# A change to a kernel

A Trainium2 kernel in Tile. Each change is traced through the code before it is run; then its result is given, and at the end why.

## The inputs

From the reference program:

~~~python
kernel_name = 'mk_adaln_d1_jaxref_r4_0a29e5'
_drawn_inputs = setup_inputs
def setup_inputs(seed: int=0):
    np.random.seed(seed)
    _w = jnp.asarray
    def _L0_attn_setup():
        import jax, jax.numpy as jnp
        import numpy as np
        B, C, L = (64, 128, 1024)
        key = jax.random.key(seed)
        x = jax.random.normal(key, (B, C, L), dtype=jnp.float32)
        return {'x': x}
    _L0_attn_in = _L0_attn_setup()
    def _L0_ffn_setup():
        import jax, jax.numpy as jnp
        import numpy as np
        D_MODEL = 1024
        D_FF = 2752
        key = jax.random.key(seed)
        k1, k2, k3, k4 = jax.random.split(key, 4)
        x = jax.random.normal(k1, (2, 512, D_MODEL), dtype=jnp.float32)
        W_gate = jax.random.normal(k2, (D_FF, D_MODEL), dtype=jnp.float32) * D_MODEL ** (-0.5)
        W_up = jax.random.normal(k3, (D_FF, D_MODEL), dtype=jnp.float32) * D_MODEL ** (-0.5)
        W_down = jax.random.normal(k4, (D_MODEL, D_FF), dtype=jnp.float32) * D_FF ** (-0.5)
        return {'x': x, 'W_gate': W_gate, 'W_up': W_up, 'W_down': W_down}
    _L0_ffn_in = _L0_ffn_setup()
    _L0_c = _w((lambda *s: np.random.randn(*s).astype(np.float32) * 0.05)(2, 1024))
    _L0_wmod = _w((lambda *s: np.random.randn(*s).astype(np.float32) * 0.05)(1024, 6 * 1024) * 1024 ** (-0.5))
    _d = {'L0_attn_x': _L0_attn_in['x'], 'L0_ffn_W_gate': _L0_ffn_in['W_gate'], 'L0_ffn_W_up': _L0_ffn_in['W_up'], 'L0_ffn_W_down': _L0_ffn_in['W_down'], 'L0_c': _L0_c, 'L0_wmod': _L0_wmod}
    _x0 = _d['L0_attn_x']
    _d['L0_attn_x'] = jax.random.normal(jax.random.fold_in(jax.random.key(seed), 1), (2, 2048, 1024), dtype=_x0.dtype)
    del _x0
    return _d
def setup_inputs(seed=0):
    import zlib
    import numpy as np
    out = dict(_drawn_inputs(seed))
    spreads = {}
    factors = {}
    for name, (base, spread) in spreads.items():
        noise = np.random.default_rng([zlib.crc32(name.encode()), seed]).standard_normal(out[name].shape)
        drawn = base * np.exp(spread * noise) if base else spread * noise
        out[name] = jnp.asarray(drawn.astype(out[name].dtype))
    for name, factor in factors.items():
        out[name] = (out[name] * factor).astype(out[name].dtype)
    return out
~~~

## The kernel

This version passes the check below. Parts that the changes do not touch are left out, as marked.

~~~python
from contextlib import ExitStack
import concourse.bass as bass
import concourse.tile as tile
from concourse import bass_isa, mybir
from concourse._compat import with_exitstack
from concourse.masks import make_identity
F32 = mybir.dt.float32
F16 = mybir.dt.float16
I32 = mybir.dt.int32
AF = mybir.ActivationFunctionType
ALU = mybir.AluOpType
AX = mybir.AxisListType
PSUM = bass.MemoryType.PSUM
DRAM = bass.MemoryType.DRAM
P = 128
D = 1024
KB = D // P
NTOK = 2048
NCH = NTOK // P
FF = 2752
NF = FF // P
FT = FF - NF * P
NP = NF // 2
KD = 20
KH = KD // 2
TU = 256
NU = NTOK // TU
EPS = 1e-5
KSC = 4096.0
BF16 = mybir.dt.bfloat16
GU_STEPS = (("X", 1), ("Y", 6), ("Z", 5), ("X", 2), ("Y", 7), ("Z", 3), ("Y", 4))
DN_STEPS = (("X", 1), ("Z", 5), ("Y", 6), ("X", 2), ("Y", 7), ("Z", 3), ("Y", 4))
PARTS = ((0, 0), (0, 1), (1, 0))
@with_exitstack
def adaln_kernel(ctx, tc, x, xT, wgp, wg20, wgl, wd, wd20, wd21, wmod, cT, out, nunits=NU):
    nc = tc.nc
    V, S, G, T, Q = nc.vector, nc.scalar, nc.gpsimd, nc.tensor, nc.sync
    const = ctx.enter_context(tc.tile_pool(name="const", bufs=1))
    small = ctx.enter_context(tc.tile_pool(name="small", bufs=2))
    tmp = ctx.enter_context(tc.tile_pool(name="tmp", bufs=2))
    evp = ctx.enter_context(tc.tile_pool(name="evp", bufs=2))
    wp = ctx.enter_context(tc.tile_pool(name="wp", bufs=5))
    dr = ctx.enter_context(tc.tile_pool(name="dr", bufs=1, space=DRAM))
    ps = ctx.enter_context(tc.tile_pool(name="ps", bufs=2, space=PSUM))
    def ct(shape, name, dt=F32):
        return const.tile(shape, dt, tag=name, name=name)
    big = ct([P, 3, KB * 2 * TU], "big")
    hbt = ct([P, 8 * 4 * TU], "hbt")
    H = ct([P, NF + 1, 2, TU], "H")
    rot = ct([P, 2 * KH * TU], "rot")
    hp = ct([P, 2, 2, 2 * TU], "hp", F16)
    wt = ct([P, 2, 2, KB, P], "wt", F16)
    bct = ct([P, 2, 2, TU], "bct")
    hb = hbt.bitcast(F16).rearrange("p (o h k c) -> p o h k c", o=8, h=2, k=4)
    rot16 = rot.bitcast(F16).rearrange("p (s h k c) -> p s h k c", s=2, h=2, k=KH)
    zt = big[:, 2].rearrange("p (k n c) -> p k n c", k=KB, n=2)
    flat = lambda t: t.rearrange("p a b -> p (a b)")
    def xtile(u):
        return big[:, u % 2].rearrange("p (k n c) -> p k n c", k=KB, n=2)
    ident = ct([P, P], "ident")
    make_identity(nc, ident)
    ones = ct([P, P], "ones")
# ... lines 63 to 65 left out
    def pow2_tail(pe, s, inv):
        r = small.tile([P, 1], F32, tag="p2r", name="p2r")
        V.reciprocal(r, pe)
        V.tensor_single_scalar(s, r, KSC, ALU.mult)
        V.tensor_single_scalar(inv, pe, 1.0 / KSC, ALU.mult)
    def pow2_from_sumsq(col, s, inv):
        a = small.tile([P, 1], F32, tag="p2a", name="p2a")
        G.partition_all_reduce(a, col, P, bass_isa.ReduceOp.max)
        b = small.tile([P, 1], F32, tag="p2b", name="p2b")
        V.tensor_single_scalar(b, a, 1e-30, ALU.max)
        c = small.tile([P, 1], I32, tag="p2c", name="p2c")
        V.tensor_scalar(c, b.bitcast(I32), 1, 0x7F800000, ALU.logical_shift_right, ALU.bitwise_and)
        d = small.tile([P, 1], I32, tag="p2d", name="p2d")
        V.tensor_single_scalar(d, c, 0x20000000, ALU.add)
        pow2_tail(d.bitcast(F32), s, inv)
    def sumsq(src, col):
        n = src.shape[-1] * (src.shape[-2] if src.ndim > 2 else 1)
        j = evp.tile([P, D], BF16, tag="junk", name="junk", bufs=1)
        p = src.shape[0]
        jv = j[0:p, 0:n]
        if src.ndim > 2:
            jv = jv.rearrange("p (a b) -> p a b", a=src.shape[1])
        S.activation(jv, src, AF.Square, accum_out=col)
    def rsqrt(dst, v, shape, pool, tag):
        s = pool.tile(shape, F32, tag=tag, name=tag + "s")
        S.activation(s, v, AF.Sqrt, bias=epst)
        n = shape[-1]
        for o in range(0, n, P):
            V.reciprocal(dst[:, o:min(n, o + P)], s[:, o:min(n, o + P)])
        V.scalar_tensor_tensor(s, v, EPS, dst, ALU.add, ALU.mult)
        V.tensor_tensor(s, s, dst, ALU.mult)
        V.tensor_scalar(s, s, -0.5, 1.5, ALU.mult, ALU.add)
        V.tensor_tensor(dst, dst, s, ALU.mult)
    def split(dst_hi, dst_lo, src, s, on_pool=False):
        if on_pool:
            G.tensor_scalar(dst_hi, src, s, 0.0, ALU.mult, ALU.add)
        else:
            S.activation(dst_hi, src, AF.Copy, scale=s)
        V.scalar_tensor_tensor(dst_lo, src, s, dst_hi, ALU.mult, ALU.subtract)
    csT = ct([P, KB, 2], "csT")
    Q.dma_start(csT, cT)
    S.activation(csT, csT, AF.Silu)
    nwm = [0]
    def mod_section(j):
        pm = [ps.tile([P, 512], F32, tag="Z", name=f"pm{j}_{h}") for h in range(2)]
        for kk in range(KB // 2):
            o = 4 * (nwm[0] % 5)
            nwm[0] += 1
            wm = H[:, o:o + 4].rearrange("p (k a) n c -> p k (a n c)", k=2)
            Q.dma_start(wm, wmod[2 * kk * P:(2 * kk + 2) * P, j * D:(j + 1) * D].rearrange("(k p) e -> p k e", p=P))
            for i in range(2):
                k = 2 * kk + i
                for h in range(2):
                    T.matmul(pm[h][0:2, :], csT[:, k, :], wm[:, i, h * 512:(h + 1) * 512],
                             start=k == 0, stop=k == KB - 1)
        row = [evp.tile([P, 512], F32, tag="ev", name=f"row{j}_{h}", bufs=3) for h in range(2)]
        for h in range(2):
            S.copy(row[h][0:2], pm[h][0:2, :])
        pt = ps.tile([P, KB, 2], F32, tag="X", name=f"pt{j}")
        for k in range(KB):
            T.transpose(pt[:, k, :], row[k // 4][0:2, (k % 4) * P:(k % 4 + 1) * P], ident[0:2, 0:2])
        m = ct([P, KB, 2], f"mod{j}")
        V.tensor_copy(m, pt)
        return m
    def gate(g):
        sg = small.tile([P, KB, 2], F32, tag="sg", name="sg")
        V.tensor_scalar(sg, g, 0.0, None, ALU.is_ge)
        V.tensor_scalar(sg, sg, 2.0, -1.0, ALU.mult, ALU.add)
        ab = small.tile([P, KB, 2], F32, tag="ab", name="ab")
        V.tensor_scalar(ab.bitcast(I32), g.bitcast(I32), 0x7FFFFFFF, None, ALU.bitwise_and)
        V.tensor_single_scalar(ab, ab, 0.25, ALU.max)
        V.tensor_tensor(g, ab, sg, ALU.mult)
    NG = NCH // 4
    mom0 = ct([P, KB, NG, 6], "mom0")
    s1 = ct([P, KB, NG], "s1")
    z11 = ct([P, KB, NG], "z11")
    z01 = ct([P, KB, NG], "z01")
    xnat = [v.rearrange("p (c e) -> p c e", c=4)
            for v in (hbt[:, 0:4 * D], hbt[:, 4 * D:8 * D], big[:, 1], rot[:, 0:4 * D])]
    stat = [dr.tile([2, 2, 4 * P], F32, tag=f"stat{g}", name=f"stat{g}") for g in range(NG)]
    mods = {}
    def load_group(g):
        xg = [xnat[2 * (g % 2) + n] for n in range(2)]
        for c in range(0, 4, 2):
            for n in range(2):
                t0 = (4 * g + c) * P
                Q.dma_start(xg[n][:, c:c + 2], x[n, t0:t0 + 2 * P, :].rearrange("(c p) e -> p c e", p=P))
        xgs[g] = xg
    xgs = {}
    def stats(g):
        xg = xgs[g]
        tok = small.tile([P, 2, 2, 4], F32, tag="tok", name="tok")
        for c0 in range(0, 4, 2):
            cc = slice(c0, c0 + 2)
            vv = small.tile([P, 2, 2], F32, tag="vv", name="vv")
            mv = small.tile([P, 2, 2], F32, tag="mv", name="mv")
            sm = small.tile([P, 2], F32, tag="sm", name="sm")
            for c in range(2):
                junk = evp.tile([P, D], BF16, tag="junk", name="junk", bufs=1)
                S.activation(junk, xg[1][:, c0 + c, :], AF.Copy, accum_out=sm[:, c:c + 1])
                st = small.tile([P, 2, 6], F32, tag="bst", name="bst")
                for h in range(2):
                    V.bn_stats(out=st[:, h, :], in_=xg[0][:, c0 + c, h * 512:(h + 1) * 512])
                V.bn_aggr(out=mv[:, c, :], in_=st)
            V.tensor_single_scalar(tok[:, 1, 1, cc], sm, -1.0 / D, ALU.mult)
            for c in range(2):
                junk = evp.tile([P, D], BF16, tag="junk", name="junk", bufs=1)
                S.activation(junk, xg[1][:, c0 + c, :], AF.Square, bias=tok[:, 1, 1, c0 + c:c0 + c + 1],
                             accum_out=sm[:, c:c + 1])
            V.tensor_single_scalar(tok[:, 1, 0, cc], mv[:, :, 0], -1.0, ALU.mult)
            V.tensor_copy(vv[:, 0], mv[:, :, 1])
            V.tensor_single_scalar(vv[:, 1], sm, 1.0 / D, ALU.mult)
            rg = small.tile([P, 4], F32, tag="rg", name="rg")
            rsqrt(rg, vv.rearrange("p n c -> p (n c)"), [P, 4], small, "rq")
            V.tensor_copy(tok[:, 0, :, cc], rg.rearrange("p (n c) -> p n c", n=2))
            for c in range(c0, c0 + 2):
                for n in range(2):
                    G.tensor_scalar(xg[n][:, c, :], xg[n][:, c, :], tok[:, 1, n, c:c + 1], tok[:, 0, n, c:c + 1],
                                    ALU.add, ALU.mult)
        p16 = ps.tile([P, P], F32, tag="st", name="p16")
        T.transpose(p16[0:16, :], tok.rearrange("p w n c -> p (w n c)"), ident)
        rows = evp.tile([P, 512], F32, tag="ev", name="rows", bufs=3)[0:16, 0:P]
        V.tensor_copy(rows, p16[0:16, :])
        Q.dma_start(stat[g].rearrange("w n (c p) -> (w n c) p", p=P), rows)
    def moments(g):
        xg = xgs[g]
        for k in range(KB):
            pz = [ps.tile([P, 512], F32, tag="XY"[n], name=f"pz{n}") for n in range(2)]
            for n in range(2):
                for c in range(4):
                    T.transpose(pz[n][:, c * P:(c + 1) * P], xg[n][:, c, k * P:(k + 1) * P], ident)
            V.bn_stats(out=mom0[:, k, g, :], in_=pz[0])
            z1 = evp.tile([P, 512], F32, tag="e1", name="z1")
            S.activation(z1, pz[1], AF.Copy, accum_out=s1[:, k, g:g + 1])
            sumsq(z1, z11[:, k, g:g + 1])
            pr = evp.tile([P, 512], F32, tag="sil", name="pr")
            V.tensor_tensor_reduce(pr, pz[0], z1, 1.0, 0.0, ALU.mult, ALU.add, accum_out=z01[:, k, g:g + 1])
# ... lines 203 to 206 left out
    inv_wd = ct([P, 5], "inv_wd")
    dgu = {(p, i): dr.tile([P, 2 * min(2, NF - 2 * p) * 4 * P], F16, tag=f"dgu{p}_{i}", name=f"dgu{p}_{i}")
           for p in range(NP + 1) for i in range(1, 8)}
    dgl = dr.tile([P, 2 * KB * P], F16, tag="dgl", name="dgl")
    dwd = {(m, i): dr.tile([P, 2 * KH * P], F16, tag=f"dwd{m}_{i}", name=f"dwd{m}_{i}")
           for m in range(4) for i in range(1, 8)}
    def wtile(n, name):
        return wp.tile([P, 2 * KH * P], F16, tag="w", name=name)[:, 0:n]
    def gu_src(p):
        return wgp[p] if p < NP else wg20
    ORDER = [i for _, i in GU_STEPS]
    PLAIN = {1: 0, 2: 1, 4: 3}
    AHEAD0, AHEAD1 = 3, 4
    def scale_of(sq, s, inv):
        c = small.tile([P, 1], F32, tag="sqc", name="sqc")
        V.tensor_reduce(c, sq, AX.X, ALU.max)
        pow2_from_sumsq(c, s, inv)
    def combine(q, i):
        a11, a12, a21, a22 = q
        if i == 6:
            G.tensor_tensor(a21, a11, a21, ALU.subtract)
            G.tensor_tensor(a22, a22, a21, ALU.subtract)
        if i == 5:
            G.tensor_tensor(a11, a22, a11, ALU.add)
        if i == 3:
            G.tensor_tensor(a12, a12, a22, ALU.subtract)
        return {3: a12, 5: a11, 6: a22, 7: a21}[i]
    class Pair:
        def __init__(self, p, slots):
            self.p, self.n = p, min(2, NF - 2 * p) * 4 * P
            self.q = [t[:, 0:self.n] for t in slots]
            self.s = s_gu[:, p:p + 1]
            self.sq = small.tile([P, 4], F32, tag="sqp", name="sqp", bufs=3)
            self.w = {}
        def load(self):
            for i in (0, 2, 3, 1):
                Q.dma_start(self.q[i], gu_src(self.p)[:, i])
        def sums(self, i):
            sumsq(self.q[i], self.sq[:, i:i + 1])
        def scale(self):
            scale_of(self.sq, self.s, inv_gu[:, self.p:self.p + 1])
            V.tensor_scalar(inv_f[:, self.p:self.p + 1], inv_gu[:, self.p:self.p + 1], mods["inv_h"], None, ALU.mult)
        def block(self, i):
            w = self.w[i] = wtile(2 * self.n, "wq")
            split(w[:, 0:self.n], w[:, self.n:], self.q[i], self.s, on_pool=i % 2 == 1)
            if i != 2:
                Q.dma_start(dgu[self.p, (1, 2, 0, 4)[i]], w)
        def operand(self, i):
            w = self.w[i] = wtile(2 * self.n, "wo")
            if i in PLAIN:
                Q.dma_start(w, dgu[self.p, i])
            else:
                split(w[:, 0:self.n], w[:, self.n:], combine(self.q, i), self.s)
                Q.dma_start(dgu[self.p, i], w)
    WDX, WDW = 2, 4
    P1, S1_ = 3, 2
    def four(base):
        return [base[:, i * D:(i + 1) * D] for i in range(4)]
    def ring(p):
        hpf = hp.rearrange("p a b c -> p (a b c)").bitcast(F32)
        at = lambda j: rot[:, j % 6 * D:(j % 6 + 1) * D] if j % 6 < 5 else hpf
        return [at(4 * p + j) for j in (0, 3, 1, 2)]
    def prep_wd():
        n = KH * P
        h = n // 2
        q = [rot[:, i * n:(i + 1) * n] for i in range(4)]
        wf = wt.rearrange("p a b c d -> p (a b c d)")
        place = [wf[:, i * n:(i + 1) * n] for i in range(3)] + [hp.rearrange("p a b c -> p (a b c)")[:, 0:n]]
        nh = 0
        for m in range(4):
            for i in range(4):
                Q.dma_start(q[i], wd[m][:, i])
            for _ in range(WDW):
                yield
            sq = small.tile([P, 8], F32, tag="sqd", name="sqd")
            for i in range(4):
                for g in range(2):
                    sumsq(q[i][:, g * h:(g + 1) * h], sq[:, 2 * i + g:2 * i + g + 1])
                if i % 2:
                    yield
            scale_of(sq, s_wd, inv_wd[:, m:m + 1])
            for i in (4, 1, 2, 6, 5, 7, 3):
                src = q[PLAIN[i]] if i in PLAIN else combine(q, i)
                for g in range(2):
                    w = place[nh % 4]
                    nh += 1
                    split(w[:, 0:h], w[:, h:n], src[:, g * h:(g + 1) * h], s_wd)
                    Q.dma_start(dwd[m, i][:, g * n:(g + 1) * n], w)
                yield
        r, r1 = rot[:, 0:D], rot[:, D:2 * D]
        V.memset(r1, 0.0)
        Q.dma_start(r, wd20)
        Q.dma_start(r1[0:FT], wd21)
        sq = small.tile([P, 2], F32, tag="sqt", name="sqt")
        for i, rr in enumerate((r, r1)):
            sumsq(rr, sq[:, i:i + 1])
        scale_of(sq, s_wd, inv_wd[:, 4:5])
        for i, rr in enumerate((r, r1)):
            ww = wt[:, i].rearrange("p h m c -> p h (m c)")
            split(ww[:, 0], ww[:, 1], rr, s_wd)
        yield
    def prep_left_over():
        r = zt.rearrange("p k n c -> p (k n c)")[:, 0:D]
        Q.dma_start(r, wgl)
        w = wtile(2 * D, "wl0")
        sq = small.tile([P, 1], F32, tag="sq1", name="sq1")
        sumsq(r, sq)
        s = small.tile([P, 1], F32, tag="swl", name="swl")
        pow2_from_sumsq(sq, s, inv_gu[:, NP + 1:NP + 2])
        V.tensor_scalar(inv_f[:, NP + 1:NP + 2], inv_gu[:, NP + 1:NP + 2], mods["inv_h"], None, ALU.mult)
        split(w[:, 0:D], w[:, D:], r, s)
        Q.dma_start(dgl, w)
        return w
    def mod_b():
        sb = mod_section(3)
        cb = mod_section(4)
        gb = mod_section(5)
        gate(gb)
        b1 = ct([P, KB, 2], "b1")
        V.tensor_single_scalar(b1, cb, 1.0, ALU.add)
        mx = small.tile([P, 2], F32, tag="mx", name="mx")
        V.tensor_reduce(mx[:, 0:1], b1.rearrange("p k n -> p (k n)"), AX.X, ALU.max, apply_absolute_value=True)
        V.tensor_reduce(mx[:, 1:2], sb.rearrange("p k n -> p (k n)"), AX.X, ALU.max, apply_absolute_value=True)
        V.scalar_tensor_tensor(mx[:, 0:1], mx[:, 0:1], 33.0, mx[:, 1:2], ALU.mult, ALU.add)
        ma = small.tile([P, 1], F32, tag="ma", name="ma")
        G.partition_all_reduce(ma, mx[:, 0:1], P, bass_isa.ReduceOp.max)
        V.tensor_single_scalar(ma, ma, 1e-15, ALU.max)
        pe = small.tile([P, 1], F32, tag="mpe", name="mpe")
        V.tensor_scalar(pe.bitcast(I32), ma.bitcast(I32), 0x7F800000, None, ALU.bitwise_and)
        sh = ct([P, 1], "sh")
        inv_h = ct([P, 1], "inv_h")
        pow2_tail(pe, sh, inv_h)
        V.tensor_scalar(b1, b1, sh, None, ALU.mult)
        V.tensor_scalar(sb, sb, sh, None, ALU.mult)
        mods.update(b1=b1, sb=sb, gb=gb, inv_h=inv_h)
    alpha = ct([P, 2, 2, KB], "alpha")
    beta = ct([P, 2, KB], "beta")
    def prep(u):
        xt, z = xtile(u), zt
        Q.dma_start(xt.rearrange("p k n c -> p (k n c)"), xT[u])
        Q.dma_start(bct, stat[u // 2][:, :, u % 2 * TU:(u % 2 + 1) * TU].partition_broadcast(P))
        E = V
        nb = [bct[:, i].rearrange("p n c -> p (n c)") for i in range(2)]
        f3 = lambda t: t.rearrange("p k n c -> p k (n c)")
        zf, xf = f3(z), f3(xt)
        for q in range(0, KB, 2):
            for k in range(q, q + 2):
                V.tensor_tensor(zf[:, k], xf[:, k], nb[1], ALU.add)
                V.tensor_tensor(zf[:, k], zf[:, k], nb[0], ALU.mult)
            yield
        new_acc = lambda: tmp.tile([P, 2 * TU], F32, tag="acc", name="acc", bufs=1)
        def total(acc):
            pm = ps.tile([P, 2 * TU], F32, tag="st", name="pst")
            T.matmul(pm, ones, acc, start=True, stop=True)
            return pm
        acc = new_acc()
        for q in range(KB):
            o = tmp.tile([P, 2, TU], F32, tag="o", name="o", bufs=3)
            for n in range(2):
                S.activation(o[:, n], z[:, q, 0], AF.Identity, scale=alpha[:, n, 0, q:q + 1], bias=beta[:, n, q:q + 1])
                V.scalar_tensor_tensor(o[:, n], z[:, q, 1], alpha[:, n, 1, q:q + 1], o[:, n], ALU.mult, ALU.add)
            E.tensor_tensor(xt[:, q], xt[:, q], o, ALU.add)
            if q:
                E.tensor_tensor(acc, xf[:, 0] if q == 1 else acc, xf[:, q], ALU.add)
            yield
        pm = total(acc)
        mean = tmp.tile([P, 2 * TU], F32, tag="r2", name="mean")
        S.copy(mean, pm)
        yield
        acc = new_acc()
        for q in range(KB):
            V.tensor_tensor(zf[:, q], xf[:, q], mean, ALU.subtract)
            if q == 0:
                S.activation(acc, zf[:, q], AF.Square)
            else:
                sq = tmp.tile([P, 2 * TU], F32, tag="o", name="sq", bufs=3)
                S.activation(sq, zf[:, q], AF.Square)
                E.tensor_tensor(acc, acc, sq, ALU.add)
            if q % 2:
                yield
        pv = total(acc)
        r2 = tmp.tile([P, 2 * TU], F32, tag="r2", name="r2")
        rsqrt(r2, pv, [P, 2 * TU], tmp, "r2")
        yield
        r2 = r2.rearrange("p (n c) -> p n c", n=2)
        for n in range(2):
            for q in range(KB):
                V.scalar_tensor_tensor(z[:, q, n], z[:, q, n], mods["b1"][:, q, n:n + 1], r2[:, n],
                                       ALU.mult, ALU.mult)
                S.activation(z[:, q, n], z[:, q, n], AF.Identity, bias=mods["sb"][:, q, n:n + 1])
                if q % 2:
                    yield
    def right_gu():
        b11, b12, b21, b22 = (zt[:, 4 * i:4 * i + 4, n] for i in range(2) for n in range(2))
        def op(i, src):
            S.copy(hb[:, i, 0], src)
            V.tensor_tensor(hb[:, i, 1], src, hb[:, i, 0], ALU.subtract)
        op(1, b11)
        V.tensor_tensor(b11, b12, b11, ALU.subtract)
        yield
        op(5, b11)
        V.tensor_tensor(b11, b22, b11, ALU.subtract)
        yield
        op(6, b11)
        op(2, b21)
        yield
        V.tensor_tensor(b21, b21, b11, ALU.subtract)
        op(0, b12)
        V.tensor_tensor(b12, b22, b12, ALU.subtract)
        yield
        op(7, b12)
        op(3, b22)
        yield
        op(4, b21)
        yield
    hb0 = hbt[:, 0:KB * 2 * TU].bitcast(F16).rearrange("p (h k c) -> p h k c", h=2, k=KB)
    def right_gu_plain():
        zf = zt.rearrange("p k n c -> p k (n c)")
        for k in range(0, KB, 2):
            kk = slice(k, k + 2)
            S.copy(hb0[:, 0, kk], zf[:, kk])
            V.tensor_tensor(hb0[:, 1, kk], zf[:, kk], hb0[:, 0, kk], ALU.subtract)
    def gu_plain(p, tick, asq):
        nf = min(2, NF - 2 * p)
        inv = inv_f[:, p:p + 1]
        pt = {(m, f): ps.tile([P, 2, TU], F32, tag="XYZ"[(4 * p + 2 * m + f) % 3], name=f"g{m}{f}")
              for m in range(2) for f in range(nf)}
        for i in range(4):
            m, kh = i // 2, i % 2
            w = pairs[p].w.pop(i).rearrange("p (h f k c) -> p h f k c", h=2, f=nf, k=4)
            for f in range(nf):
                for k in range(4):
                    for j, (wa, ha) in enumerate(PARTS):
                        T.matmul(pt[m, f].rearrange("p n c -> p (n c)"), w[:, wa, f, k], hb0[:, ha, 4 * kh + k],
                                 start=kh == 0 and k == 0 and j == 0, stop=kh == 1 and k == 3 and j == 2)
            if kh:
                for f in range(nf):
                    if m == 0:
                        sil = evp.tile([P, 2, TU], F32, tag="ev", name="silp", bufs=3)
                        S.activation(sil, pt[m, f], AF.Silu, scale=inv)
                        pt["s", f] = sil
                    else:
                        V.scalar_tensor_tensor(H[:, 2 * p + f], pt[m, f], inv, pt["s", f], ALU.mult, ALU.mult)
            tick(i)
        sumsq(H[:, 2 * p:2 * p + nf].rearrange("p f n c -> p (f n c)"), asq[:, p:p + 1])
    def run_gen(g):
        return next(g, 0) != 0
    gbw = ct([P, KB, 2], "gbw")
    gbt = ct([P, KB, 2], "gbt")
    def gu_pair(u, p, ws, asq, tick):
        nf = min(2, NF - 2 * p)
        acc = {a: ps.tile([P, 2, TU], F32, tag=a, name=f"p{a}") for a in "XYZ"}
        pt = {a: acc[a][:, 0:nf] for a in "XYZ"}
        inv = inv_f[:, p:p + 1]
        et = lambda tag, **kw: evp.tile([P, 2, TU], F32, tag=tag, name=tag, **kw)[:, 0:nf]
# ... lines 462 to 487 left out
                V.tensor_tensor(u2, pt["Z"], u2, ALU.add)
# ... lines 489 to 497 left out
    def gu_left_over(u, w, asq):
        pl = ps.tile([P, 2, TU], F32, tag="X", name="pl")
# ... lines 500 to 508 left out
        sl = evp.tile([P, 2, TU], F32, tag="sil", name="sil")
        up = evp.tile([P, 2, TU], F32, tag="ev", name="up", bufs=3)
# ... lines 511 to 515 left out
    def unit(u, side, nxt):
        xt = xtile(u)
        asq = small.tile([P, NP + 2], F32, tag="asq", name="asq")
        sc = [small.tile([P, 1], F32, tag=f"sA{i}", name=f"sA{i}") for i in range(2)]
        iv = [small.tile([P, 1], F32, tag=f"iA{i}", name=f"iA{i}") for i in range(2)]
        def close_scale(i, lo, hi):
            c = small.tile([P, 1], F32, tag="cm", name="cm")
            V.tensor_reduce(c, asq[:, lo:hi], AX.X, ALU.max)
            pow2_from_sumsq(c, sc[i], iv[i])
        hq = {(i, n): H[:, KH * i:KH * (i + 1), n] for i in range(2) for n in range(2)}
        b11, b12, b21, b22 = hq[0, 0], hq[0, 1], hq[1, 0], hq[1, 1]
        CH = ((0, 4), (4, 7), (7, 10))
        def right_dn(si):
            i = DN_STEPS[si][1]
            dst = rot16[:, si % 2]
            for lo, hi in CH:
                c = lambda t: t[:, lo:hi]
                if i == 5:
                    G.tensor_tensor(c(b11), c(b12), c(b11), ALU.subtract)
                if i == 6:
                    G.tensor_tensor(c(b11), c(b22), c(b11), ALU.subtract)
                if i == 7:
                    G.tensor_tensor(c(b12), c(b22), c(b12), ALU.subtract)
                if i == 4:
                    G.tensor_tensor(c(b21), c(b21), c(b11), ALU.subtract)
                src = c({1: b11, 5: b11, 6: b11, 2: b21, 7: b12, 3: b22, 4: b21}[i])
                split(dst[:, 0, lo:hi], dst[:, 1, lo:hi], src, sc[0])
        wd_gen = prep_wd()
        over = []
        for p in range(NP + 1):
            if u == 0:
                def tick(i):
                    build0(4 * p + i + 1 + AHEAD0)
                    if p + 2 <= NP and i == 3 - AHEAD0:
                        pairs[p + 2] = Pair(p + 2, four(big[:, 1 + p % 2]))
                        pairs[p + 2].load()
                    if p + 2 <= NP:
                        if 0 < i < 3:
                            pairs[p + 2].sums(2 * i - 2)
                            pairs[p + 2].sums(2 * i - 1)
                        if i == 3:
                            pairs[p + 2].scale()
                    if p:
                        run_gen(wd_gen)
                        if i % WDX == 0:
                            run_gen(wd_gen)
                    if p == NP:
                        if i == 0:
                            over.append(prep_left_over())
                        run_gen(side)
                gu_plain(p, tick, asq)
            elif u == 1:
                def tick(si):
                    build1(7 * p + si + 1 + AHEAD1)
                    if si == 0 and p + 1 <= NP:
                        pairs[p + 1] = Pair(p + 1, ring(p + 1))
                        pairs[p + 1].load()
                    if p >= P1 and si % S1_ == 0:
                        run_gen(side)
                gu_pair(u, p, pairs[p].w.pop, asq, tick)
            else:
                def ws(i):
                    n = 2 * min(2, NF - 2 * p) * 4 * P
                    w = wtile(n, f"w{p}_{i}")
                    Q.dma_start(w, dgu[p, i])
                    return w
                def tick(si):
                    if si % 3 == 0:
                        run_gen(side)
# ... lines 585 to 587 left out
        if u == 0:
            for _ in wd_gen:
                pass
            w = over[0]
        else:
            w = wtile(2 * D, "wl")
            Q.dma_start(w, dgl)
        right_dn(0)
        gu_left_over(u, w, asq)
        close_scale(1, NP, NP + 2)
        if u == 0:
            for m in range(KB):
                V.tensor_scalar(gbw[:, m], mods["gb"][:, m], inv_wd[:, m % 4:m % 4 + 1], None, ALU.mult)
            V.tensor_scalar(gbt, mods["gb"], inv_wd[:, 4:5], None, ALU.mult)
        cA = small.tile([P, KB, 2], F32, tag="cA", name="cA")
        cB = small.tile([P, KB, 2], F32, tag="cB", name="cB")
        V.tensor_scalar(cA, gbw, iv[0], None, ALU.mult)
        V.tensor_scalar(cB, gbt, iv[1], None, ALU.mult)
        acc = {(a, h): ps.tile([P, 2, TU], F32, tag=a, name=f"d{a}{h}") for a in "XYZ" for h in range(2)}
        def add_to(a, h, j, m, n):
            V.scalar_tensor_tensor(xt[:, m, n], acc[a, h][:, j], cA[:, m, n:n + 1], xt[:, m, n], ALU.mult, ALU.add)
        TO = {0: ("12", "21", "22"), 1: ("22",), 2: ("12",), 3: ("11",), 4: ("22",), 5: ("12",), 6: ("21",)}
        seen = set()
        for si, (a, i) in enumerate(DN_STEPS):
            if si + 1 < 7:
                right_dn(si + 1)
            else:
                for f in range(2):
                    n = FT if f else P
                    split(hp[0:n, f, 0], hp[0:n, f, 1], H[0:n, KD + f].rearrange("p n c -> p (n c)"), sc[1][0:n])
            for mm in range(4):
                h, j = mm // 2, mm % 2
                w = wtile(2 * KH * P, f"wd{i}_{mm}")
                Q.dma_start(w, dwd[mm, i])
                w = w.rearrange("p (g h k c) -> p g h k c", g=2, h=2, k=KH // 2)
                for k in range(KH):
                    for jj, (wa, ha) in enumerate(PARTS):
                        T.matmul(acc[a, h][:, j], w[:, k // 5, wa, k % 5], rot16[:, si % 2, ha, k], start=(a, h) not in seen,
                                 stop=k == KH - 1 and jj == 2, skip_group_check=True)
                        seen.add((a, h))
            for h in range(2):
                for to in TO[si]:
                    for j in range(2):
                        add_to(a, h, j, 2 * h + j + 4 * (to[0] == "2"), int(to[1] == "2"))
            if nxt is not None:
                if si < 4:
                    for _ in range(4):
                        run_gen(side)
                if si == 3:
                    for _ in side:
                        pass
                if si >= 4:
                    run_gen(nxt)
                    run_gen(nxt)
        if u == 0 and nxt is not None:
            pairs[0] = Pair(0, ring(0))
            pairs[0].load()
            for i in range(AHEAD1 + 1):
                build1(i)
        for m in range(KB):
            pB = ps.tile([P, 2 * TU], F32, tag="XZ"[m % 2], name="pB")
            for i in range(6):
                k, (wa, ha) = i // 3, PARTS[i % 3]
                n = FT if k else P
                T.matmul(pB, wt[0:n, k, wa, m, :], hp[0:n, k, ha, :], start=i == 0, stop=i == 5)
            for n in range(2):
                V.scalar_tensor_tensor(xt[:, m, n], pB[:, n * TU:(n + 1) * TU], cB[:, m, n:n + 1], xt[:, m, n],
                                       ALU.mult, ALU.add)
            if m % 2:
                Q.dma_start(out[u][:, m - 1:m + 1], xt[:, m - 1:m + 1].rearrange("p m n c -> p m (n c)"))
    def build0(g):
        if g // 4 <= NP:
            pairs[g // 4].block(g % 4)
    def build1(g):
        if g // 7 <= NP:
            pairs[g // 7].operand(ORDER[g % 7])
    pairs = {0: Pair(0, four(big[:, 1]))}
    mods[0] = mod_section(0)
    load_group(0)
    load_group(1)
    stats(0)
    g0 = prep(0)
    stats(1)
    moments(0)
    load_group(2)
    mods[1] = mod_section(1)
    stats(2)
    moments(1)
    load_group(3)
    stats(3)
    moments(2)
    for _ in range(4):
        next(g0)
    moments(3)
    mods[2] = mod_section(2)
    pairs[0].load()
    for i in range(4):
        pairs[0].sums(i)
    sa, ca, ga = mods[0], mods[1], mods[2]
    nk = lambda t: t.rearrange("p k n -> p n k")
    bn = lambda t: nk(t).unsqueeze(2).broadcast_to([P, 2, 2, KB])
# ... lines 689 to 691 left out
    V.tensor_single_scalar(a1, ca, 1.0, ALU.add)
    gate(ga)
    aa = nmk("aa")
    V.tensor_tensor(aa, bn(a1), bm(a1), ALU.mult)
# ... lines 696 to 704 left out
    for k in range(KB):
        V.bn_aggr(out=mv0[:, k, :], in_=mom0[:, k])
    V.tensor_single_scalar(Sz[:, :, 0], mv0[:, :, 0], float(NTOK), ALU.mult)
    V.tensor_tensor(Zz[:, 0, 0], mv0[:, :, 0], mv0[:, :, 0], ALU.mult)
# ... lines 709 to 723 left out
    V.tensor_tensor(mx, Zz[:, :, 0], Zz[:, :, 1], ALU.max)
    V.tensor_tensor(Zz, Zz, over_m(mx), ALU.subtract)
    S.activation(Zz, Zz, AF.Exp, scale=float(NTOK) ** -0.5)
    V.tensor_tensor(mx, Zz[:, :, 0], Zz[:, :, 1], ALU.add)
    V.reciprocal(mx, mx)
    V.tensor_tensor(Zz, Zz, over_m(mx), ALU.mult)
    V.tensor_tensor(Zz, Zz, eye, ALU.add)
    V.tensor_tensor(Zz, Zz, bn(ga), ALU.mult)
    V.tensor_tensor(alpha, Zz, bm(a1), ALU.mult)
    V.tensor_tensor(us, Zz, bm(sa), ALU.mult)
    V.tensor_tensor(beta, us[:, :, 0], us[:, :, 1], ALU.add)
    pairs[1] = Pair(1, four(rot))
    pairs[1].load()
    mod_b()
    pairs[0].scale()
    for i in range(AHEAD0 + 1):
        build0(i)
    for _ in g0:
        pass
    right_gu_plain()
    for i in range(4):
        pairs[1].sums(i)
    pairs[1].scale()
    for u in range(nunits):
        last = u + 1 == nunits
        unit(u, iter(()) if last else prep(u + 1), None if last else right_gu())
def layouts(L0_attn_x, L0_ffn_W_gate, L0_ffn_W_up, L0_ffn_W_down, L0_c, L0_wmod):
    import numpy as np
    A = np.ascontiguousarray
    x = A(L0_attn_x)
    n = NF * P
    gate = np.asarray(L0_ffn_W_gate)
    up = np.asarray(L0_ffn_W_up)
    down = np.asarray(L0_ffn_W_down)
    wm = np.stack([w[:n].reshape(NF, P, 2, 4, P).transpose(0, 4, 2, 3, 1) for w in (gate, up)], axis=2)
    wgp = A(wm[:2 * NP].reshape(NP, 2, P, 4, 4 * P).transpose(0, 2, 3, 1, 4).reshape(NP, P, 4, 8 * P))
    wg20 = A(wm[2 * NP].reshape(P, 4, 4 * P))
    wgl = A(np.concatenate([w[n:].reshape(FT, KB, P).transpose(2, 1, 0) for w in (gate, up)], axis=2).reshape(P, D))
    dT = down.T
    d6 = dT[:KD * P].reshape(2, KH, P, 2, 4, P).transpose(4, 2, 3, 0, 1, 5)
    return dict(
        x=x,
        xT=A(x.reshape(2, NU, TU, KB, P).transpose(1, 4, 3, 0, 2).reshape(NU, P, KB * 2 * TU)),
        wgp=wgp,
        wg20=wg20,
# ... lines 769 to 773 left out
        cT=A(np.asarray(L0_c).reshape(2, KB, P).transpose(2, 1, 0)),
    )
def kernel(**inputs):
# ... lines 777 to 781 left out
    for name, a in layouts(**{k: np.asarray(v) for k, v in inputs.items()}).items():
        arrays[f"in_{name}_dram"] = a
        args[name] = nc.dram_tensor(f"in_{name}_dram", a.shape, mybir.dt.from_np(a.dtype), kind="ExternalInput").ap()
    args["out"] = nc.dram_tensor("out_0_dram", (NU, P, KB, 2 * TU), F32, kind="ExternalOutput").ap()
# ... lines 786 to 792 left out
~~~

## The check

Each version is built for the chip and then run in the instruction-level simulator with its race detector on. The run must end, and the outputs must be finite and agree with the reference within bounds. A version can fail by a data race, a semaphore race, a deadlock, NaN or inf, wrong values, a read of memory that it has not written, or a refusal by the build. The simulator fills memory that was never written with NaN and refuses most reads of bytes that still belong to an earlier tile. Tile gives a tile its slot at its first write; tiles of one tag take their slots in the order in which the code first writes them, while other ready work may be reordered; a deadlock over slots is found when the kernel is built.

## Change 1, to the kernel above

~~~diff
--- before.py
+++ after.py
@@ -30,6 +30,7 @@
 BF16 = mybir.dt.bfloat16
 GU_STEPS = (("X", 1), ("Y", 6), ("Z", 5), ("X", 2), ("Y", 7), ("Z", 3), ("Y", 4))
 DN_STEPS = (("X", 1), ("Z", 5), ("Y", 6), ("X", 2), ("Y", 7), ("Z", 3), ("Y", 4))
+LAST = ((0, 0, 0, P), (0, 0, 1, P), (0, 1, 0, P), (1, 0, 0, P), (1, 1, 0, FT))
 PARTS = ((0, 0), (0, 1), (1, 0))
 @with_exitstack
 def adaln_kernel(ctx, tc, x, xT, wgp, wg20, wgl, wd, wd20, wd21, wmod, cT, out, nunits=NU):
@@ -102,31 +103,40 @@
         else:
             S.activation(dst_hi, src, AF.Copy, scale=s)
         V.scalar_tensor_tensor(dst_lo, src, s, dst_hi, ALU.mult, ALU.subtract)
-    csT = ct([P, KB, 2], "csT")
-    Q.dma_start(csT, cT)
-    S.activation(csT, csT, AF.Silu)
+    csT = ct([P, KB, 32], "csT")
+    V.memset(csT, 0.0)
+    craw = small.tile([P, KB, 2], F32, tag="craw", name="craw", bufs=1)
+    Q.dma_start(craw, cT)
+    S.activation(csT[:, :, 0:2], craw, AF.Silu)
+    sel = ct([P, 2, 2], "sel")
+    iv4 = ident.rearrange("p (a h c) -> p a h c", a=2, h=2)[:, :, :, 0:2]
+    V.tensor_tensor(sel, iv4[:, 0], iv4[:, 1], ALU.add)
     nwm = [0]
-    def mod_section(j):
-        pm = [ps.tile([P, 512], F32, tag="Z", name=f"pm{j}_{h}") for h in range(2)]
+    slots = [H[:, 4 * i:4 * i + 4].rearrange("p (k a) n c -> p k (a n c)", k=2) for i in range(5)]
+    slots.insert(3, wt.rearrange("p a b c d -> p (a b c d)").bitcast(F32).rearrange("p (k c) -> p k c", k=2))
+    def mod_section(j, slots, tag):
+        pm = ps.tile([P, 512], F32, tag=tag, name=f"pm{j}")
         for kk in range(KB // 2):
-            o = 4 * (nwm[0] % 5)
+            wm = slots[nwm[0] % len(slots)]
             nwm[0] += 1
-            wm = H[:, o:o + 4].rearrange("p (k a) n c -> p k (a n c)", k=2)
             Q.dma_start(wm, wmod[2 * kk * P:(2 * kk + 2) * P, j * D:(j + 1) * D].rearrange("(k p) e -> p k e", p=P))
             for i in range(2):
-                k = 2 * kk + i
                 for h in range(2):
-                    T.matmul(pm[h][0:2, :], csT[:, k, :], wm[:, i, h * 512:(h + 1) * 512],
-                             start=k == 0, stop=k == KB - 1)
-        row = [evp.tile([P, 512], F32, tag="ev", name=f"row{j}_{h}", bufs=3) for h in range(2)]
-        for h in range(2):
-            S.copy(row[h][0:2], pm[h][0:2, :])
-        pt = ps.tile([P, KB, 2], F32, tag="X", name=f"pt{j}")
-        for k in range(KB):
-            T.transpose(pt[:, k, :], row[k // 4][0:2, (k % 4) * P:(k % 4 + 1) * P], ident[0:2, 0:2])
-        m = ct([P, KB, 2], f"mod{j}")
-        V.tensor_copy(m, pt)
-        return m
+                    o = 32 * (2 * i + h)
+                    T.matmul(pm[o:o + 32], csT[:, 2 * kk + i], wm[:, i, h * 512:(h + 1) * 512],
+                             start=kk == 0, stop=kk == KB // 2 - 1, skip_group_check=True)
+            yield
+        row = evp.tile([P, 512], F32, tag="ev", name=f"row{j}", bufs=3)
+        S.copy(row, pm)
+        pt = ps.tile([P, KB // 2, 2, 2], F32, tag=tag, name=f"pt{j}")
+        for k in range(KB // 2):
+            T.matmul(pt[:, k], row[:, k * P:(k + 1) * P], sel, start=k == 0, stop=k == KB // 2 - 1,
+                     skip_group_check=True)
+        m = mods[j] = ct([P, KB, 2], f"mod{j}")
+        V.tensor_copy(m.rearrange("p (h k) n -> p k h n", h=2), pt)
+    def section(j):
+        for _ in mod_section(j, slots[0:4], "Z"):
+            pass
     def gate(g):
         sg = small.tile([P, KB, 2], F32, tag="sg", name="sg")
         V.tensor_scalar(sg, g, 0.0, None, ALU.is_ge)
@@ -136,7 +146,8 @@
         V.tensor_single_scalar(ab, ab, 0.25, ALU.max)
         V.tensor_tensor(g, ab, sg, ALU.mult)
     NG = NCH // 4
-    mom0 = ct([P, KB, NG, 6], "mom0")
+    hpf = hp.rearrange("p a b c -> p (a b c)").bitcast(F32)
+    mom0 = hpf[:, 0:KB * NG * 6].rearrange("p (k g s) -> p k g s", k=KB, g=NG)
     s1 = ct([P, KB, NG], "s1")
     z11 = ct([P, KB, NG], "z11")
     z01 = ct([P, KB, NG], "z01")
@@ -263,7 +274,6 @@
     def four(base):
         return [base[:, i * D:(i + 1) * D] for i in range(4)]
     def ring(p):
-        hpf = hp.rearrange("p a b c -> p (a b c)").bitcast(F32)
         at = lambda j: rot[:, j % 6 * D:(j % 6 + 1) * D] if j % 6 < 5 else hpf
         return [at(4 * p + j) for j in (0, 3, 1, 2)]
     def prep_wd():
@@ -304,6 +314,7 @@
         for i, rr in enumerate((r, r1)):
             ww = wt[:, i].rearrange("p h m c -> p h (m c)")
             split(ww[:, 0], ww[:, 1], rr, s_wd)
+        S.copy(wt[FT:P, 1, 0], wt[0:FT, 1, 0])
         yield
     def prep_left_over():
         r = zt.rearrange("p k n c -> p (k n c)")[:, 0:D]
@@ -318,10 +329,9 @@
         Q.dma_start(dgl, w)
         return w
     def mod_b():
-        sb = mod_section(3)
-        cb = mod_section(4)
-        gb = mod_section(5)
-        gate(gb)
+        section(3)
+        section(4)
+        sb, cb = mods[3], mods[4]
         b1 = ct([P, KB, 2], "b1")
         V.tensor_single_scalar(b1, cb, 1.0, ALU.add)
         mx = small.tile([P, 2], F32, tag="mx", name="mx")
@@ -338,7 +348,7 @@
         pow2_tail(pe, sh, inv_h)
         V.tensor_scalar(b1, b1, sh, None, ALU.mult)
         V.tensor_scalar(sb, sb, sh, None, ALU.mult)
-        mods.update(b1=b1, sb=sb, gb=gb, inv_h=inv_h)
+        mods.update(b1=b1, sb=sb, inv_h=inv_h)
     alpha = ct([P, 2, 2, KB], "alpha")
     beta = ct([P, 2, KB], "beta")
     def prep(u):
@@ -355,10 +365,11 @@
                 V.tensor_tensor(zf[:, k], zf[:, k], nb[0], ALU.mult)
             yield
         new_acc = lambda: tmp.tile([P, 2 * TU], F32, tag="acc", name="acc", bufs=1)
-        def total(acc):
-            pm = ps.tile([P, 2 * TU], F32, tag="st", name="pst")
-            T.matmul(pm, ones, acc, start=True, stop=True)
-            return pm
+        def total(acc, name):
+            t = tmp.tile([P, 2 * TU], F32, tag="o", name=name, bufs=3)
+            G.partition_all_reduce(t, acc, P, bass_isa.ReduceOp.add)
+            S.activation(t, t, AF.Copy, scale=1.0 / D)
+            return t
         acc = new_acc()
         for q in range(KB):
             o = tmp.tile([P, 2, TU], F32, tag="o", name="o", bufs=3)
@@ -369,9 +380,8 @@
             if q:
                 E.tensor_tensor(acc, xf[:, 0] if q == 1 else acc, xf[:, q], ALU.add)
             yield
-        pm = total(acc)
-        mean = tmp.tile([P, 2 * TU], F32, tag="r2", name="mean")
-        S.copy(mean, pm)
+        yield
+        mean = total(acc, "mean")
         yield
         acc = new_acc()
         for q in range(KB):
@@ -384,7 +394,9 @@
                 E.tensor_tensor(acc, acc, sq, ALU.add)
             if q % 2:
                 yield
-        pv = total(acc)
+        yield
+        pv = total(acc, "var")
+        yield
         r2 = tmp.tile([P, 2 * TU], F32, tag="r2", name="r2")
         rsqrt(r2, pv, [P, 2 * TU], tmp, "r2")
         yield
@@ -396,6 +408,39 @@
                 S.activation(z[:, q, n], z[:, q, n], AF.Identity, bias=mods["sb"][:, q, n:n + 1])
                 if q % 2:
                     yield
+    def first_load():
+        Q.dma_start(big[:, 0], xT[0])
+        Q.dma_start(bct, stat[0][:, :, 0:TU].partition_broadcast(P))
+        for k in range(KB):
+            for i, op in ((1, ALU.add), (0, ALU.mult)):
+                G.tensor_tensor(zf0[:, k], xf0[:, k] if i else zf0[:, k], bct[:, i].rearrange("p n c -> p (n c)"), op)
+    def first_y():
+        x0 = xtile(0)
+        pm = ps.tile([P, 2 * TU], F32, tag="st", name="pmean")
+        for q in range(KB):
+            o = tmp.tile([P, 2, TU], F32, tag="o", name="o", bufs=3)
+            for n in range(2):
+                S.activation(o[:, n], zt[:, q, 0], AF.Identity, scale=alpha[:, n, 0, q:q + 1], bias=beta[:, n, q:q + 1])
+                V.scalar_tensor_tensor(o[:, n], zt[:, q, 1], alpha[:, n, 1, q:q + 1], o[:, n], ALU.mult, ALU.add)
+            (G if q % 3 == 1 else V).tensor_tensor(x0[:, q], x0[:, q], o, ALU.add)
+            T.matmul(pm, ones, xf0[:, q], start=q == 0, stop=q == KB - 1)
+        pv = ps.tile([P, 2 * TU], F32, tag="st", name="pvar")
+        for q in range(KB):
+            V.tensor_tensor(zf0[:, q], xf0[:, q], pm, ALU.subtract)
+            sq = tmp.tile([P, 2 * TU], F32, tag="o", name="sq", bufs=3)
+            S.activation(sq, zf0[:, q], AF.Square)
+            T.matmul(pv, ones, sq, start=q == 0, stop=q == KB - 1)
+        r2 = tmp.tile([P, 2 * TU], F32, tag="r2", name="r20")
+        rsqrt(r2, pv, [P, 2 * TU], tmp, "r2")
+        for q in range(KB):
+            for n in range(2):
+                V.scalar_tensor_tensor(zt[:, q, n], zt[:, q, n], mods["b1"][:, q, n:n + 1], r2[:, n * TU:(n + 1) * TU],
+                                       ALU.mult, ALU.mult)
+                S.activation(zt[:, q, n], zt[:, q, n], AF.Identity, bias=mods["sb"][:, q, n:n + 1])
+            S.copy(hb0[:, 0, q], zf0[:, q])
+            V.tensor_tensor(hb0[:, 1, q], zf0[:, q], hb0[:, 0, q], ALU.subtract)
+    zf0 = zt.rearrange("p k n c -> p k (n c)")
+    xf0 = xtile(0).rearrange("p k n c -> p k (n c)")
     def right_gu():
         b11, b12, b21, b22 = (zt[:, 4 * i:4 * i + 4, n] for i in range(2) for n in range(2))
         def op(i, src):
@@ -420,12 +465,6 @@
         op(4, b21)
         yield
     hb0 = hbt[:, 0:KB * 2 * TU].bitcast(F16).rearrange("p (h k c) -> p h k c", h=2, k=KB)
-    def right_gu_plain():
-        zf = zt.rearrange("p k n c -> p k (n c)")
-        for k in range(0, KB, 2):
-            kk = slice(k, k + 2)
-            S.copy(hb0[:, 0, kk], zf[:, kk])
-            V.tensor_tensor(hb0[:, 1, kk], zf[:, kk], hb0[:, 0, kk], ALU.subtract)
     def gu_plain(p, tick, asq):
         nf = min(2, NF - 2 * p)
         inv = inv_f[:, p:p + 1]
@@ -541,11 +580,17 @@
                 src = c({1: b11, 5: b11, 6: b11, 2: b21, 7: b12, 3: b22, 4: b21}[i])
                 split(dst[:, 0, lo:hi], dst[:, 1, lo:hi], src, sc[0])
         wd_gen = prep_wd()
+        gb_gen = mod_section(5, slots[4:6], "st")
         over = []
         for p in range(NP + 1):
             if u == 0:
                 def tick(i):
                     build0(4 * p + i + 1 + AHEAD0)
+                    if p == 1:
+                        next(gb_gen)
+                    if p == 2 and i == 0:
+                        next(gb_gen, 0)
+                        gate(mods[5])
                     if p + 2 <= NP and i == 3 - AHEAD0:
                         pairs[p + 2] = Pair(p + 2, four(big[:, 1 + p % 2]))
                         pairs[p + 2].load()
@@ -597,8 +642,8 @@
         close_scale(1, NP, NP + 2)
         if u == 0:
             for m in range(KB):
-                V.tensor_scalar(gbw[:, m], mods["gb"][:, m], inv_wd[:, m % 4:m % 4 + 1], None, ALU.mult)
-            V.tensor_scalar(gbt, mods["gb"], inv_wd[:, 4:5], None, ALU.mult)
+                V.tensor_scalar(gbw[:, m], mods[5][:, m], inv_wd[:, m % 4:m % 4 + 1], None, ALU.mult)
+            V.tensor_scalar(gbt, mods[5], inv_wd[:, 4:5], None, ALU.mult)
         cA = small.tile([P, KB, 2], F32, tag="cA", name="cA")
         cB = small.tile([P, KB, 2], F32, tag="cB", name="cB")
         V.tensor_scalar(cA, gbw, iv[0], None, ALU.mult)
@@ -615,6 +660,7 @@
                 for f in range(2):
                     n = FT if f else P
                     split(hp[0:n, f, 0], hp[0:n, f, 1], H[0:n, KD + f].rearrange("p n c -> p (n c)"), sc[1][0:n])
+                S.copy(hp[FT:P, 1, 0], hp[0:FT, 1, 1])
             for mm in range(4):
                 h, j = mm // 2, mm % 2
                 w = wtile(2 * KH * P, f"wd{i}_{mm}")
@@ -646,10 +692,8 @@
                 build1(i)
         for m in range(KB):
             pB = ps.tile([P, 2 * TU], F32, tag="XZ"[m % 2], name="pB")
-            for i in range(6):
-                k, (wa, ha) = i // 3, PARTS[i % 3]
-                n = FT if k else P
-                T.matmul(pB, wt[0:n, k, wa, m, :], hp[0:n, k, ha, :], start=i == 0, stop=i == 5)
+            for i, (k, wa, ha, n) in enumerate(LAST):
+                T.matmul(pB, wt[0:n, k, wa, m, :], hp[0:n, k, ha, :], start=i == 0, stop=i == len(LAST) - 1)
             for n in range(2):
                 V.scalar_tensor_tensor(xt[:, m, n], pB[:, n * TU:(n + 1) * TU], cB[:, m, n:n + 1], xt[:, m, n],
                                        ALU.mult, ALU.add)
@@ -661,28 +705,24 @@
     def build1(g):
         if g // 7 <= NP:
             pairs[g // 7].operand(ORDER[g % 7])
-    pairs = {0: Pair(0, four(big[:, 1]))}
-    mods[0] = mod_section(0)
+    pairs = {0: Pair(0, four(H[:, 12:20].rearrange("p a n c -> p (a n c)")))}
     load_group(0)
     load_group(1)
     stats(0)
-    g0 = prep(0)
+    section(0)
     stats(1)
     moments(0)
     load_group(2)
-    mods[1] = mod_section(1)
+    section(1)
     stats(2)
     moments(1)
     load_group(3)
     stats(3)
     moments(2)
-    for _ in range(4):
-        next(g0)
+    first_load()
+    section(2)
     moments(3)
-    mods[2] = mod_section(2)
     pairs[0].load()
-    for i in range(4):
-        pairs[0].sums(i)
     sa, ca, ga = mods[0], mods[1], mods[2]
     nk = lambda t: t.rearrange("p k n -> p n k")
     bn = lambda t: nk(t).unsqueeze(2).broadcast_to([P, 2, 2, KB])
@@ -732,15 +772,15 @@
     V.tensor_tensor(alpha, Zz, bm(a1), ALU.mult)
     V.tensor_tensor(us, Zz, bm(sa), ALU.mult)
     V.tensor_tensor(beta, us[:, :, 0], us[:, :, 1], ALU.add)
+    for i in range(4):
+        pairs[0].sums(i)
+    mod_b()
+    pairs[0].scale()
+    first_y()
+    for i in range(AHEAD0 + 1):
+        build0(i)
     pairs[1] = Pair(1, four(rot))
     pairs[1].load()
-    mod_b()
-    pairs[0].scale()
-    for i in range(AHEAD0 + 1):
-        build0(i)
-    for _ in g0:
-        pass
-    right_gu_plain()
     for i in range(4):
         pairs[1].sums(i)
     pairs[1].scale()
~~~

### Trace

1. Hunks in order.
   - `LAST` lists five (k, weight half, H half, rows) terms.
   - `csT` grows to [P,KB,32], zero-filled, with raw input in `craw`. `sel` [P,2,2] is made from `ident`.
   - `mod_section` becomes a generator over `slots` (five H views plus a `wt` view). It uses one PSUM bank for four 32-row outputs and sums them with `sel`.
   - `mom0` moves into `hp`.
   - `prep_wd` and `unit` each get a copy from partitions 0-63 to 64-127.
   - `mod_b` loses section 5. `total` moves to GpSimd and tag "o".
   - `first_load`/`first_y` replace `prep(0)` and `right_gu_plain`.
   - Section 5 runs in the ticks of unit 0 on tag "st".
   - `pairs[0]` moves to H[:, 12:20]. The top-level order changes.

2. Modulation matmuls. For kk=0: i=0,h=0 goes to rows 0-31, i=0,h=1 to 32-63, i=1,h=0 to 64-95, i=1,h=1 to 96-127, all in one bank. Each has `start=kk == 0`. Does one start wipe another group's bits? The Trainium skill's PSUM page says `first_mm` clears the bank only over the quadrants the matmul writes; M=32 at a multiple of 32 is exactly one quadrant, so the four groups are independent. Each accumulates over kk=0..3, with stop at 3. All use K=128, so these are column tiles of one row span, and the page allows different column tiles in one bank. The TensorE tiling page permits output starts at 0/32/64/96.

3. Stationary operand: `csT[:, 2*kk+i]` is [P,32]. `V.memset(csT, 0.0)` writes all of it and the Silu overwrites columns 0:2, so rows 2..31 of each quadrant come out 0. `S.copy(row, pm)` therefore reads only written rows.

4. Summation. `iv4[:, a, h, c]` picks identity column 64a+32h+c, c<2. `sel[p,h,c]` is 1 when p=32(2a+h)+c for either a, which matches o=32(2i+h). So pt[e,k,h,n] is the sum over i of row[32(2i+h)+n, 128k+e]. The destination `"p (h k) n -> p k h n"` puts it at block 4h+k, and column h*512+k*128+e is block 4h+k. Correct. In `pt` only k=0 has start; it clears the whole bank's bits, and k=1..3 write other columns with clear bits, so they overwrite. Correct.

5. Slots. After the insert the list is H0, H4, H8, wt, H12, H16. `wt` holds 2*2*8*128 f16 = 4096 halves = 2048 f32, which is [P,2,1024]; an H view is 4*2*256 = 2048 f32, same shape. `section` uses the first four, nwm 0..19 over five sections. Does this meet `pairs[0]`? It owns H12..19, disjoint from H0..11 and `wt`. `wt` is next written in `prep_wd`, after `mod_b`.

6. Section 5. `next(gb_gen)` runs at p=1, i=0..3: four yields, kk=0..3, nwm 20..23, slots H12, H16, H12, H16. Is `pairs[0]` still being read from there? `build0(0..3)` emits all four of its blocks before `unit(0)`, so these loads follow in code order and Tile tracks the write after read. H12 is written by `gu_plain` only at p=6. At p=2,i=0 `next(gb_gen, 0)` runs the tail and sets `mods[5]`, then `gate(mods[5])`. First use is `gbw` after the loop. For u>0 the generator is never started, so no instruction is emitted.

7. PSUM tags: X, Y, Z, st with 2 buffers each make eight banks. "st" carries p16, then pmean and pvar, then pm5 and pt5; pmean is still read while pvar is written, one in each of the tag's two buffers, and each other earlier one has its reader emitted before. `row5` takes an "ev" slot at p=2,i=0, when both `silp` tiles of p=1 have been consumed at i=3. No cycle.

8. `mom0` in `hpf`: 8*4*6 = 192 f32 of 1024. It is read by `bn_aggr` before `prep_wd` uses `hp` as a place. `hpf` is now defined in the outer scope, before `ring` uses it.

9. `first_load`. big[:,0] and big[:,2] are not among `xnat` (hbt, big[:,1], rot). `stat[0]` is written by `stats(0)`. For i=1: xf0+bct[1] into zf0; for i=0: zf0*bct[0]. Same as `prep`. GpSimd operands are all SBUF.

10. `first_y`. o, residual add, then `T.matmul(pm, ones, xf0[:, q])` over q=0..7. The old `total` gave the mean directly from `ones`, so its fill (in left-out lines) must carry 1/D; the new `total` multiplies by `1.0 / D`, which agrees. `V.tensor_tensor(zf0, xf0, pm)` has one PSUM input, legal. zt is fully read by loop one before it is overwritten. rsqrt reads pv in two instructions, one PSUM input each. b1, r2, sb follow `prep`'s formula. hb0 lies over hbt[0:4096], last read by `moments(2)`. `mods["b1"]` comes from `mod_b` before. `zf0`, `xf0`, `hb0` are bound before the call.

11. `total` in `prep`: could "o" with 3 buffers lock up? mean holds one slot through q=7; sq for q=1..7 needs one at a time and is released by its add. Two slots remain. Slots come from a free pool, so no cycle. After `total` has scaled it in place, var is read by rsqrt only. acc has one buffer: the first acc is released by the all-reduce, and the second's first write depends on mean, which follows it. `partition_all_reduce` reads and writes SBUF; ordering across cores is by Tile's semaphores.

12. Extra yields: 29 in all. `if si == 3: for _ in side` drains the rest, so none are lost.

13. `LAST`. FT = 2752-21*128 = 64. Old k=1 terms were hi·hi, hi·lo, lo·hi over 64 rows. New (1,0,0,P): rows 0-63 hi·hi, and rows 64-127 wt hi copy times hp[0:64,1,1] = lo. Then (1,1,0,64) is lo·hi. Equal. Are rows 64-127 overwritten later? The split of `r1` writes all 128 rows of wt[:,1], and the copy comes after it. In hp the split writes rows 0:64 and the copy is after the f loop, before the pB matmuls. Both ScalarE copies start at partitions 0 and 64. The Trainium skill's VectorE page models input and output start quadrants separately; nothing found forbids the shift on ScalarE.

14. Moved pairs. `sq` of pair 0 is written after alpha, and `scale` follows `mod_b`, which sets `inv_h`. `pairs[1]` in rot loads after `moments(3)`. `pairs[2]` at big[:,1] loads in unit 0, when xnat is finished. `pairs[3]` at big[:,2] loads at p=1, after hb0 has been made from zt.

15. Space. Large printed buffers: const 164864, wp 25600, evp 16384, tmp 12288 bytes, 219136 in all. The change adds 960 (csT), 16 (sel), 64 (craw) and takes 768 (mom0), about +272 bytes. Left-out constants prevent a full total. The sum already exceeds 208 KiB, so the builder's limit is higher than that and the margin is unknown; growth is small.

16. Weighing. No printed line yields a wrong value, an unordered access or a slot cycle. The riskiest new access is the 32-row output at partitions 96-127 sharing a bank with three other starts, closed by the per-quadrant zero region and `sel`'s matching index. Remaining risk is a build refusal over space or that tile position. A pass is expected.

Verdict before the run: it passes the check (chance of passing: 77 in 100).

### Result

The version passed the check.

## Why change 1 passed

A near version deadlocked:

~~~text
DeadlockException: Deadlock detected!
Tile r2_4272 (needed by I-4275, InstReciprocal from kernel.py::95) is waiting for a slot of tag 'r2' (without tag= or offset=, a tile's tag is its name) of pool 'tmp' (bufs=2); all of that tag's slots are held by r2s_4273, var_4269.
Tile wo_4877 (needed by I-4879, InstActivation from kernel.py::104) is waiting for a slot of tag 'w' of pool 'wp' (bufs=5); all of that tag's slots are held by wo_4756, wo_4758, wo_4764, wo_4769, wo_4771.
If the tiles on a line above must be live at the same time, raise bufs= for their tag or give some of them another tag.
  line 826, in kernel: with tile.TileContext(nc) as tc:
~~~

From that version to this one:

~~~diff
--- before.py
+++ after.py
@@ -367,5 +367,5 @@
         new_acc = lambda: tmp.tile([P, 2 * TU], F32, tag="acc", name="acc", bufs=1)
         def total(acc, name):
-            t = tmp.tile([P, 2 * TU], F32, tag="r2", name=name)
+            t = tmp.tile([P, 2 * TU], F32, tag="o", name=name, bufs=3)
             G.partition_all_reduce(t, acc, P, bass_isa.ReduceOp.add)
             S.activation(t, t, AF.Copy, scale=1.0 / D)
~~~

The riskiest place is the variance in `prep`. The old `pv` was a PSUM tile of tag "st"; the change puts it into SBUF, and `rsqrt` keeps three tiles live at once. `S.activation(s, v, AF.Sqrt, bias=epst)` writes `r2s`, `V.reciprocal(dst...)` is the first write of `r2`, and only afterwards does `V.scalar_tensor_tensor(s, v, EPS, dst, ALU.add, ALU.mult)` read `v` for the last time. `r2s` and `r2` both carry tag "r2", which has two buffers.

The passing line `t = tmp.tile([P, 2 * TU], F32, tag="o", name=name, bufs=3)` takes the variance out of that tag: two tiles, two slots. In the near version it had `tag="r2"`, so three tiles needed two slots. The message says so: `r2_4272` waits for its `InstReciprocal` while `r2s_4273, var_4269` hold everything; `var` cannot leave before a read that needs `r2`.

The line about `wo_4877` is likely a consequence: the `AHEAD1 + 1` = 5 operands built ahead fill the five "w" slots, and the matmuls that free them need activations from the blocked `prep`.

In "o" the load fits: `mean` plus passing `sq` tiles, then `var`, in three slots. In `first_y`, `pv` stays in PSUM.

The trace in hindsight. Step 11 looked at the right tile: it asked whether "o" could lock up and counted `mean`, `sq` and `var`. It did not count tag "r2", where `r2s` and `r2` already fill both slots while `var` is still to be read; that count is why `var` could not take tag "r2" with its two buffers. Step 10 inferred the fill of `ones`, which stands in left-out lines, from how the old `total` was used, and step 15 could not form a full space total. Step 13 closed the partition-shifting ScalarE copies on finding no rule against them. The pass settles these for build and simulator: space, the 32-row outputs, the copies. Their behaviour on a chip was not run.

To carry over. When a change moves a helper's input into a tile pool, count every tile of that tag the helper holds before the input's last read, the helper's own temporaries and output included, against `bufs`.
